# A change to a kernel

A Trainium2 kernel in raw Bass. Each change is traced through the code before it is run; then its result is given, and at the end why.

## The inputs

From the reference program:

~~~python
kernel_name = 'mk_lm_tower_d1_tok_ids768_r4_c03f96'
~~~

The reference program's inputs, by name, type and shape:

~~~text
x: int32 [8, 256]
mask_BS_f1_0: float32 [8, 256]
L0_tok_W3: float32 [64, 5, 3]
L0_tok_W5: float32 [64, 5, 5]
L0_tok_W7: float32 [64, 5, 7]
L0_tok_ln_gamma: float32 [192]
L0_tok_ln_beta: float32 [192]
L0_attn_Wq: float32 [192, 256]
L0_attn_Wk: float32 [192, 256]
L0_attn_Wv: float32 [192, 256]
L0_attn_Wo: float32 [256, 192]
L0_attn_Wg: float32 [192, 192]
L0_ffn_router_w: float32 [192, 8]
L0_ffn_w_gate: float32 [8, 192, 192]
L0_ffn_w_up: float32 [8, 192, 192]
L0_ffn_w_down: float32 [8, 192, 192]
L0_ffn_ws_gate: float32 [192, 768]
L0_ffn_ws_up: float32 [192, 768]
L0_ffn_ws_down: float32 [768, 192]
L0_ffn_sg_w: float32 [192, 1]
L0_ffn_sg_b: float32 [1]
~~~

## The kernel

This version passes the check below. Parts that the changes do not touch are left out, as marked.

~~~python
from contextlib import ExitStack
import concourse.bass as bass
import numpy as np
from concourse import mybir
F32 = mybir.dt.float32
F32R = mybir.dt.float32r
I32 = mybir.dt.int32
U32 = mybir.dt.uint32
ALU = mybir.AluOpType
AX = mybir.AxisListType
ACT = mybir.ActivationFunctionType
AX = mybir.AxisListType
P = 128
B, S, D = 8, 256, 192
TILES = B * S // P
GROUPS = 4
GT = TILES // GROUPS
GN = GT * P
D1 = D - P
HEADS, HD = 4, 64
TAPS, CLS = 7, 5
WIN = TAPS * CLS
EXPERTS, HID = 8, 192
SLOTS = 2 * TILES + EXPERTS - 1
LANES = 3
ROUNDS = SLOTS // LANES
SHARED = 768
HTILES = SHARED // P
CHUNK = 2 * HID
CHUNKS = EXPERTS + 2 * SHARED // CHUNK
ROUTER = 32
WIN_LO = 64
UROWS = WIN_LO + WIN
def pieces(xt, blocks, cols, tok):
    for a, b in ((0, 0), (0, 1), (1, 0), (2, 2), (2, 3)):
        yield xt[:, a, tok], blocks[:, b, cols]
def tower(nc, windows, classes, conv_w, tok_mask, gamma, beta, w_qk, w_vg, w_o, ident_in, w_gu, w_dn, w_sdn,
          w_router, gate_bias, counting, out):
    ctx = ExitStack()
    with ctx:
        def sb(name, shape, dt=F32):
            return ctx.enter_context(nc.sbuf_tensor(name, shape, dt))
        def sem(name):
            return ctx.enter_context(nc.semaphore(name))
        sorted_x = nc.dram_tensor("sorted_x", [SLOTS * P, D], F32, kind="Internal").ap()
        sorted_y = nc.dram_tensor("sorted_y", [SLOTS * P, D], F32, kind="Internal").ap()
        bank = [ctx.enter_context(nc.psum_tensor(f"bank{i}", [P, 512], F32)) for i in range(8)]
        h = sb("h", [P, TILES, D])
        ident = sb("ident", [P, P])
# ... lines 50 to 54 left out
        mean3 = sb("mean3", [P, TILES])
        rstd3 = sb("rstd3", [P, TILES])
        half_neg = sb("half_neg", [P, GT])
        zero = sb("zero", [P, D])
        wgu = sb("wgu", [P, 4, CHUNKS * CHUNK], F32R)
        stage = sb("stage", [P, LANES, 2, CHUNK])
        count = sb("count", [P, P + TILES + EXPERTS + SLOTS])
        below, steps = count[:, 0:P], count[:, P:P + TILES]
        desc, slot_no = count[:, P + TILES:P + TILES + EXPERTS], count[:, P + TILES + EXPERTS:]
        ones = sb("ones", [P, P])
        raw_r = sb("raw_r", [P, 2, ROUTER])
        wr = sb("wr", [P, 4, ROUTER], F32R)
# ... lines 67 to 73 left out
        def sa(name, shape, dt=F32):
            return early.enter_context(nc.sbuf_tensor(name, shape, dt))
# ... lines 76 to 100 left out
        recB = sa("recB", [P, GT, HEADS, HD])
        oT = sa("oT", [P, 2, GN])
        early.close()
        x3 = sb("x3", [P, TILES, D])
        x3t = sb("x3t", [P, 3, B * S], F32R)
        hid = sb("hid", [P, HTILES, GN])
        sg = sb("sg", [P, 2, GN])
        wdn = sb("wdn", [P, EXPERTS, 2, D])
        wsdn = sb("wsdn", [P, HTILES, D])
# ... lines 110 to 115 left out
        one = sb("one", [P, TILES, 1])
        alpha = sb("alpha", [P, 2, TILES])
        taken = sb("taken", [P, TILES, EXPERTS])
        run = sb("run", [P, 2, EXPERTS + TILES, EXPERTS])
# ... lines 120 to 123 left out
        expert = sb("expert", [1, SLOTS], I32)
        pos_f = sb("pos_f", [P, 2, TILES])
        pos = sb("pos", [P, 2, TILES], I32)
        xs = sb("xs", [P, 2, LANES, D])
        xst = sb("xst", [P, 3, LANES * P], F32R)
        sgs = sb("sgs", [P, LANES, HID])
        hs = sb("hs", [P, LANES, HID])
        hsT = sb("hsT", [P, 2, LANES * P])
        ys = sb("ys", [P, LANES, D])
        back = [x3, wgu[:, 0, 0:TILES * D].bitcast(F32).rearrange("p (t d) -> p t d", d=D)]
        s_win0 = sem("s_win0")
        s_win = sem("s_win")
        s_small = sem("s_small")
# ... lines 137 to 177 left out
        s_zx = sem("s_zx")
        s_wst = [sem(f"s_wst{j}") for j in range(LANES)]
        s_ghi = sem("s_ghi")
        s_glo = sem("s_glo")
        s_cst = sem("s_cst")
        s_wr = sem("s_wr")
        s_wdn = sem("s_wdn")
        s_x3 = sem("s_x3")
        s_T3 = sem("s_T3")
        s_hi3 = sem("s_hi3")
# ... lines 188 to 196 left out
        s_cnt = sem("s_cnt")
        s_pos = sem("s_pos")
        s_eid = sem("s_eid")
        s_scat = sem("s_scat")
        s_sgu = sem("s_sgu")
        s_sg = sem("s_sg")
        s_hid = sem("s_hid")
# ... lines 204 to 206 left out
        s_xT = sem("s_xT")
# ... lines 208 to 213 left out
        s_hTc = sem("s_hTc")
        s_dn = sem("s_dn")
        s_ys = sem("s_ys")
        s_st = [sem(f"s_st{j}") for j in range(LANES)]
        s_back = [sem(f"s_back{t}") for t in range(TILES)]
        s_sum = sem("s_sum")
        s_out = sem("s_out")
        def wait(eng, s, value):
            if not isinstance(value, int) or value > 0:
                eng.wait_ge(s, value)
        def wait_apart(eng, s, value):
            eng.wait_ge(s, value)
            eng.sem_inc(s_passed, 1)
        def down_bank(j):
            return bank[4][:, 0:D] if j == 2 else bank[7][:, j * D:(j + 1) * D]
        def gate_of(g, t):
            return gt[:, bass.ds(g % 2, 1), t, :]
        def tile_of(x, g, t):
            return x[:, bass.ds(g * GT + t, 1)]
        block = ctx.enter_context(nc.Block())
        @block.sync
        def _(sp):
            sp.dma_start(cls[:, :], classes).then_inc(s_small, 16)
            sp.dma_start(ids[:, 0, :], windows[:, 0:GN]).then_inc(s_win0, 16)
            sp.dma_start(raw_qk, w_qk).then_inc(s_aw, 16)
            sp.dma_start(raw_vg, w_vg).then_inc(s_aw, 16)
            sp.dma_start(wo[:, :, :], w_o).then_inc(s_idn, 16)
            sp.dma_start(ids[:, 1, :], windows[:, GN:2 * GN]).then_inc(s_win, 16)
            sp.dma_start(count[:, :], counting).then_inc(s_cst, 16)
            sp.dma_start(raw_r[:, :, :], w_router).then_inc(s_cst, 16)
            sp.dma_start(gb[:, :], gate_bias).then_inc(s_cst, 16)
            sp.wait_ge(s_const, 1)
            sp.dma_start(sorted_x.rearrange("(s p) d -> p s d", p=P),
                         zero[:, :].unsqueeze(1).to_broadcast([P, SLOTS, D])).then_inc(s_zx, 16)
            sp.wait_ge(s_wlo, 2)
            for g in range(GROUPS):
                if g in (1, 2):
                    sp.wait_ge(s_oh, g)
                    sp.wait_ge(s_win, 16 * g)
                    sp.dma_start(ids[:, (g + 1) % 2, :], windows[:, (g + 1) * GN:(g + 2) * GN]).then_inc(s_win, 16)
                for j in range(LANES):
                    if g:
                        sp.wait_ge(s_glo, LANES * (g - 1) + j + 1)
                    sp.dma_start(stage[:, j, :, :], w_gu[:, LANES * g + j, :, :]).then_inc(s_wst[j], 16)
            sp.wait_ge(s_pv, 8 * GROUPS)
            sp.dma_start(wsdn[:, :, :], w_sdn).then_inc(s_wdn, 16)
            sp.dma_start(wdn[:, :, :, :], w_dn).then_inc(s_wdn, 16)
            def load(i, odd):
                for j in range(LANES):
                    sp.dma_start(xs[:, odd, j, :], sorted_x[bass.ds((i * LANES + j) * P, P), :]
                                 ).then_inc(s_xl[odd * LANES + j], 16)
            def store(i):
                for j in range(LANES):
                    sp.wait_ge(s_ys, LANES * i + j + 1)
                    sp.dma_start(sorted_y[bass.ds((i * LANES + j) * P, P), :], ys[:, j, :]).then_inc(s_st[j], 16)
            sp.wait_ge(s_scat, 16 * 2 * TILES)
            load(0, 0)
            load(1, 1)
            sp.wait_ge(s_xT, 1)
            load(2, 0)
            with sp.Fori(0, (ROUNDS - 3) // 2) as n:
                for k in range(2):
                    sp.wait_ge(s_xT, 2 * n + k + 2)
                    load(2 * n + k + 3, 1 - k)
                    store(2 * n + k)
            for i in range(ROUNDS - 3, ROUNDS):
                store(i)
            for t in range(TILES):
                sp.wait_ge(s_sum, 2 * t + 2)
                sp.wait_ge(s_shr, t + 1)
                sp.dma_start(out[:, t * D:(t + 1) * D], h[:, t, :]).then_inc(s_out, 16)
            sp.wait_ge(s_out, 16 * TILES)
        @block.gpsimd
        def _(pool):
            pool.memset(zero[:, :], 0.0).then_inc(s_const, 1)
            pool.memset(half_neg[:, :], -0.5).then_inc(s_const, 1)
            pool.memset(qz[:, :, :], 0.0).then_inc(s_const, 1)
            def rsqrt(k, g):
                pool.wait_ge(s_ve[k], g + 1)
                out = rstd[:, k, :] if k < 2 else rstd3[:, bass.ds(g * GT, GT)]
                var = var_eps[:, k, :] if k < 2 else var_eps3[:, bass.ds(g * GT, GT)]
                pool.tensor_tensor(out, var, half_neg[:, :], ALU.pow).then_inc(s_rs[k], 1)
            def affine(g, n):
                wait_apart(pool, s_ev, 8 * g + n + 1)
                diag = sT[:, n % 4, :].rearrange("p (b q) -> p b q", q=P)[:, 0::2, :]
                pool.affine_select(out=diag, in_=diag, compare_op=ALU.is_ge, fill=0.0, base=0,
                                   pattern=[[0, 2], [1, P]], channel_multiplier=-1).then_inc(s_mask, 1)
            def low_chunk(g, j):
                pool.wait_ge(s_ghi, LANES * g + j + 1)
                at = bass.ds((LANES * g + j) * CHUNK, CHUNK)
                pool.tensor_tensor(wgu[:, 1::2, at], stage[:, j, :, :], wgu[:, 0::2, at].bitcast(F32),
                                   ALU.subtract).then_inc(s_glo, 1)
            def attention(g, before, more):
                if before:
                    for j in range(LANES):
                        low_chunk(g - 1, j)
                if more:
                    rsqrt(0, g + 1)
                for n in range(8):
                    affine(g, n)
                    if n == 3 and more:
                        rsqrt(1, g + 1)
                    if n == 4 and not more:
                        rsqrt(2, g - 1)
                if before and more:
                    rsqrt(2, g - 1)
            pool.wait_ge(s_const, 2)
            rsqrt(0, 0)
            pool.memset(vp[:, :, :, :], 1.0).then_inc(s_const, 1)
            pool.memset(ones[:, :], 1.0).then_inc(s_const, 1)
            pool.wait_ge(s_whi, 2)
            pool.tensor_tensor(wvg[:, 1::2, :], raw_vg, wvg[:, 0::2, :].bitcast(F32), ALU.subtract).then_inc(s_wlo, 1)
            rsqrt(1, 0)
            attention(0, False, True)
# ... lines 328 to 332 left out
            rsqrt(2, GROUPS - 1)
            pool.wait_ge(s_zx, 16)
            pool.wait_ge(s_pos, 1)
            for t in range(TILES):
                for k in range(2):
                    pool.indirect_dma_start(out=sorted_x, out_offset=bass.IndirectOffsetOnAxis(
                        ap=pos[:, k, t:t + 1].bitcast(U32), axis=0), in_=x3[:, t, :], in_offset=None,
                        bounds_check=SLOTS * P - 1, oob_is_err=True).then_inc(s_scat, 16)
            for j in range(LANES):
                pool.wait_ge(s_st[j], 16 * ROUNDS)
            for t in range(TILES):
                for k in range(2):
                    pool.indirect_dma_start(out=back[k][:, t, :], out_offset=None, in_=sorted_y,
                                            in_offset=bass.IndirectOffsetOnAxis(
                        ap=pos[:, k, t:t + 1].bitcast(U32), axis=0),
                        bounds_check=SLOTS * P - 1, oob_is_err=True).then_inc(s_back[t], 16)
        @block.scalar
        def _(act):
            act.dma_start(cw[:, :], conv_w).then_inc(s_small, 16)
# ... lines 352 to 355 left out
            def embed(g):
                for t in range(GT):
                    if t % 2 == 0:
                        act.wait_ge(s_conv, 2 * g + t // 2 + 1)
                    act.activation(emb[:, t, :], bank[t // 2][:, (t % 2) * D:(t % 2 + 1) * D], ACT.Copy,
                                   scale=msk[:, bass.ds(g * GT + t, 1)]).then_inc(s_emb, 1)
            def high(g):
                act.wait_ge(s_T, g + 1)
                act.activation(xt[:, 0, :], bank[0][:, :], ACT.Copy).then_inc(s_hi, 1)
                act.activation(xt[0:D1, 2, :], bank[1][0:D1, :], ACT.Copy).then_inc(s_hi, 1)
# ... lines 366 to 381 left out
            def high3(g):
                act.wait_ge(s_T3, g + 1)
                tok = slice(g * GN, (g + 1) * GN)
                act.activation(x3t[:, 0, tok], bank[0][:, :], ACT.Copy).then_inc(s_hi3, 1)
                act.activation(x3t[0:D1, 2, tok], bank[1][0:D1, :], ACT.Copy).then_inc(s_hi3, 1)
# ... lines 387 to 403 left out
            def numerators(g, hd):
                act.wait_ge(s_pv, 8 * g + 2 * hd + 2)
                act.activation(numden[:, hd, :], bank[6 + hd % 2][:, :], ACT.Copy).then_inc(s_nd, 1)
            def high_chunk(g, j):
                act.wait_ge(s_wst[j], 16 * g + 16)
                act.activation(wgu[:, 0::2, bass.ds((LANES * g + j) * CHUNK, CHUNK)], stage[:, j, :, :],
                               ACT.Copy).then_inc(s_ghi, 1)
            def attention(g, more):
                feature_parts(g)
                if more:
                    embed(g + 1)
                values_gates(g)
                heads(g, more)
# ... lines 417 to 432 left out
            def logits(g):
                act.wait_ge(s_lgT, g + 1)
                if g >= 2:
                    act.wait_ge(s_lg, g - 1)
                act.activation(lgT[:, g % 2, :], bank[6][0:ROUTER, :], ACT.Copy).then_inc(s_lgc, 1)
            def shared(g, first, behind):
                for m in range(first, behind):
                    act.wait_ge(s_sgu, HTILES * g + m + 1)
                    wait(act, s_hid, HTILES * g + m - 1)
                    act.activation(sg[:, m % 2, :], bank[2 + 2 * (m % 2)][:, :], ACT.Silu).then_inc(s_sg, 1)
# ... lines 443 to 451 left out
            act.activation(one[:, :, 0], lg[:, :, EXPERTS], ACT.Tanh, bias=half_gb[:, 0:1], scale=0.5).then_inc(s_exp, 1)
            shared(0, 4, HTILES)
            shared(1, 0, HTILES)
            shared(2, 0, 2)
            def high_rows(i):
                act.wait_ge(s_xT, i + 1)
                act.activation(xst[:, 0, :], bank[0][:, 0:LANES * P], ACT.Copy).then_inc(s_xhi, 1)
                act.activation(xst[0:D1, 2, :], bank[1][0:D1, 0:LANES * P], ACT.Copy).then_inc(s_xhi, 1)
            def gate(i, j):
                act.wait_ge(s_gu, LANES * i + j + 1)
                act.activation(sgs[:, j, :], bank[2 + j][:, 0:HID], ACT.Silu).then_inc(s_si, 1)
            def results(i):
                for j in range(LANES):
                    act.wait_ge(s_dn, LANES * i + (2, 2, 3)[j])
                    if not isinstance(i, int) or i:
                        act.wait_ge(s_st[j], 16 * i)
                    act.activation(ys[:, j, :], down_bank(j), ACT.Copy).then_inc(s_ys, 1)
            def round_(i, before, more):
                gate(i, 0)
                gate(i, 1)
                gate(i, 2)
                if more:
                    high_rows(i + 1)
                if before:
                    results(i - 1)
                act.wait_ge(s_hT, i + 1)
                act.activation(hsT[:, 0, :], bank[5][:, 0:LANES * P], ACT.Copy).then_inc(s_hTc, 1)
                act.activation(hsT[0:HID - P, 1, :], bank[6][0:HID - P, 0:LANES * P], ACT.Copy).then_inc(s_hTc, 1)
# ... lines 480 to 482 left out
                round_(i, True, True)
            round_(ROUNDS - 1, True, False)
            results(ROUNDS - 1)
            shared(2, 2, HTILES)
            shared(3, 0, HTILES)
        @block.vector
        def _(dve):
            def make_onehot(g):
                dve.tensor_scalar(onehot[:, :], ids[:, bass.ds(g % 2, 1), :].rearrange("p a n -> p (a n)"), cls[0:UROWS, 0:1], None,
                                  ALU.is_equal).then_inc(s_oh, 1)
            def statistics(k, g, src, eps):
                for t in range(GT):
                    dve.bn_stats(stat[:, k, t, :], src(t)).then_inc(s_bn[k], 1)
                wait_apart(dve, s_bn[k], g * GT + GT)
                for t in range(GT):
                    dve.bn_aggr(mv[:, k, t, :], stat[:, k, t, :]).then_inc(s_mv[k], 1)
                dve.wait_ge(s_mv[k], g * GT + GT)
                dve.tensor_scalar(var_eps[:, k, :] if k < 2 else var_eps3[:, bass.ds(g * GT, GT)], mv[:, k, :, 1], eps, None, ALU.add).then_inc(s_ve[k], 1)
                if k == 2:
                    dve.tensor_copy(mean3[:, bass.ds(g * GT, GT)], mv[:, k, :, 0]).then_inc(s_mean, 1)
            def embedding_norm(g, n):
                dve.wait_ge(s_rs[0], g + 1)
                for t in range(GT):
                    dve.scalar_tensor_tensor(out=emb[:, t, :], in0=emb[:, t, :], scalar=mv[:, 0, t, 0:1],
                                             in1=gam[:, :], op0=ALU.subtract, op1=ALU.mult).then_inc(s_gam, 1)
                for t in range(GT):
                    dve.wait_ge(s_gam, GT * g + t + 1)
                    dve.scalar_tensor_tensor(out=tile_of(h, g, t)[:, 0, :], in0=emb[:, t, :],
                                             scalar=rstd[:, 0, t:t + 1],
                                             in1=bet[:, :], op0=ALU.mult, op1=ALU.add).then_inc(s_h0, 1)
                wait_apart(dve, s_h0, GT * g + GT)
# ... lines 514 to 548 left out
            def residual(g):
                for t in range(GT):
                    dve.wait_ge(s_wo, 2 * g + t // 2 + 1)
                    b = bank[2 + t // 2]
                    gg = gate_of(g, t)[:, 0, :]
                    dve.scalar_tensor_tensor(out=gg, in0=gg, scalar=1.0,
                                             in1=b[:, (t % 2) * D:(t % 2 + 1) * D], op0=ALU.add,
                                             op1=ALU.mult).then_inc(s_wog, 1)
                for t in range(GT):
                    hh = tile_of(h, g, t)
                    dve.wait_ge(s_wog, 4 * g + t + 1)
                    dve.scalar_tensor_tensor(out=hh, in0=gate_of(g, t), scalar=0.5, in1=hh, op0=ALU.mult,
                                             op1=ALU.add).then_inc(s_res, 1)
            def normed3(g):
                dve.wait_ge(s_mean, g + 1)
                dve.wait_ge(s_rs[2], g + 1)
                for t in range(GT * g, GT * g + GT):
                    dve.tensor_scalar(x3[:, t, :], h[:, t, :], mean3[:, t:t + 1], rstd3[:, t:t + 1], ALU.subtract,
                                      ALU.mult).then_inc(s_x3, 1)
            def low3(g):
                dve.wait_ge(s_hi3, 2 * g + 2)
                tok = slice(g * GN, (g + 1) * GN)
                dve.tensor_tensor(x3t[:, 1, tok], bank[0][:, :], x3t[:, 0, tok].bitcast(F32),
                                  ALU.subtract).then_inc(s_lo3, 1)
                dve.tensor_tensor(x3t[D1:P, 2, tok], bank[1][0:D1, :], x3t[0:D1, 2, tok].bitcast(F32),
                                  ALU.subtract).then_inc(s_lo3, 1)
            def logits(g):
                dve.wait_ge(s_lg, g + 1)
# ... lines 577 to 579 left out
            def shared_hidden(g, m):
                dve.wait_ge(s_sg, HTILES * g + m + 1)
                dve.tensor_tensor(hid[:, m, :], bank[3 + 2 * (m % 2)][:, :], sg[:, m % 2, :],
                                  ALU.mult).then_inc(s_hid, 1)
            def attention(g, before, more):
                if more:
                    dve.wait_ge(s_win, 16 * g + 16)
                    make_onehot(g + 1)
                features(g, 0)
                if before:
                    reciprocals(g - 1)
                features(g, 1)
                if before:
                    divide(g - 1)
                if more:
                    wait_apart(dve, s_emb, GT * (g + 2))
                    statistics(0, g + 1, lambda t: emb[:, t, :], 1e-12)
                if not more:
                    normed3(0)
                if before:
                    residual(g - 1)
                if not more:
                    normed3(1)
                if more:
                    embedding_norm(g + 1, 0)
                    statistics(1, g + 1, lambda t: tile_of(h, g + 1, t)[:, 0, :], 1e-5)
                    normed(g + 1)
                    low(g + 1)
                if before:
                    wait_apart(dve, s_res, GT * g)
                    statistics(2, g - 1, lambda t: tile_of(h, g - 1, t)[:, 0, :], 1e-5)
# ... lines 611 to 623 left out
            dve.tensor_tensor(wqk[:, 1::2, :], raw_qk[:, :, :], wqk[:, 0::2, :].bitcast(F32),
                              ALU.subtract).then_inc(s_wlo, 1)
            normed(0)
            low(0)
            dve.wait_ge(s_const, 5)
            attention(0, False, True)
            with dve.Fori(1, GROUPS - 1) as g:
                attention(g, True, True)
            dve.wait_ge(s_wr, 2)
            dve.tensor_tensor(wr[:, 1::2, :], raw_r[:, :, :], wr[:, 0::2, :].bitcast(F32), ALU.subtract).then_inc(s_wr, 1)
            attention(GROUPS - 1, True, False)
            low3(0)
# ... lines 636 to 653 left out
            def step(ins):
                chain[0] += 1
                ins.then_inc(s_r, 1)
                dve.wait_ge(s_r, chain[0])
# ... lines 658 to 715 left out
            step(dve.tensor_reduce(expert_f[:, :, 0], at_slot[:, :, :], AX.X, ALU.add))
            dve.tensor_scalar(expert[:, :], expert_f[:, :, 0], float(EXPERTS - 1), None, ALU.min).then_inc(s_eid, 1)
            def add_shared(g):
                for t in range(GT):
                    if t % 2 == 0:
                        dve.wait_ge(s_sdn, 2 * g + t // 2 + 1)
                    n = GT * g + t
                    dve.scalar_tensor_tensor(out=h[:, n, :], in0=bank[6 + t // 2][:, (t % 2) * D:(t % 2 + 1) * D],
                                             scalar=alpha[:, 0, n:n + 1], in1=h[:, n, :], op0=ALU.mult,
                                             op1=ALU.add).then_inc(s_shr, 1)
            add_shared(0)
            for m in range(HTILES):
                shared_hidden(1, m)
            add_shared(1)
            for m in range(2):
                shared_hidden(2, m)
            def low_rows(i):
                dve.wait_ge(s_xhi, 2 * i + 2)
                dve.tensor_tensor(xst[:, 1, :], bank[0][:, 0:LANES * P], xst[:, 0, :].bitcast(F32),
                                  ALU.subtract).then_inc(s_xlo, 1)
                dve.tensor_tensor(xst[D1:P, 2, :], bank[1][0:D1, 0:LANES * P], xst[0:D1, 2, :].bitcast(F32),
                                  ALU.subtract).then_inc(s_xlo, 1)
            def round_(i, more):
                for j in range(LANES):
                    dve.wait_ge(s_si, LANES * i + j + 1)
                    dve.tensor_tensor(hs[:, j, :], bank[2 + j][:, HID:2 * HID], sgs[:, j, :],
                                      ALU.mult).then_inc(s_hs, 1)
                if more:
                    low_rows(i + 1)
            low_rows(0)
            with dve.Fori(0, ROUNDS - 1) as i:
                round_(i, True)
            round_(ROUNDS - 1, False)
            def add_routed(t):
                dve.wait_ge(s_back[t], 32)
                for k in range(2):
                    if k:
                        dve.wait_ge(s_sum, 2 * t + 1)
                    dve.scalar_tensor_tensor(out=h[:, t, :], in0=back[k][:, t, :], scalar=gates[:, k, t:t + 1],
                                             in1=h[:, t, :], op0=ALU.mult, op1=ALU.add).then_inc(s_sum, 1)
            added = 0
            for g, m, upto in [(2, 2, 0), (2, 3, 0), (2, 4, 1), (2, 5, 4)] + \
                    [(3, m, n) for m, n in enumerate((6, 8, 10, 11, 13, TILES))]:
                shared_hidden(g, m)
                for t in range(added, upto):
                    add_routed(t)
                added = upto
                if m == HTILES - 1:
                    if g == GROUPS - 1:
                        dve.wait_ge(s_sum, 2 * TILES)
                    add_shared(g)
        @block.tensor
        def _(pe):
            def embed(g):
                pe.wait_ge(s_oh, g + 1)
                wait(pe, s_lo, 2 * g)
                for t in range(GT):
                    mm = pe.matmul(bank[t // 2][:, (t % 2) * D:(t % 2 + 1) * D], onehot[:, t * P:(t + 1) * P],
                                   cwr[:, :], start=True, stop=True)
                    if t % 2:
                        mm.then_inc(s_conv, 1)
            def transposes(g):
                pe.wait_ge(s_xn, GT * g + GT)
                for t in range(GT):
                    pe.transpose(bank[0][:, t * P:(t + 1) * P], xn[:, t, 0:P], ident[:, :])
                for t in range(GT):
                    mm = pe.transpose(bank[1][0:D1, t * P:(t + 1) * P], xn[:, t, P:D], ident[:, :])
                mm.then_inc(s_T, 1)
            def scores(g, n):
                hd, b = n // 2, n % 2
                if n >= 2:
                    pe.wait_ge(s_ev, 8 * g + n - 1)
                if n % 4 == 0:
                    pe.wait_ge(s_phi, 6 * g + (3 if n == 0 else 6))
                for kt in range(2):
                    o = b * S + kt * P
                    mm = pe.matmul(bank[4 + n % 2][:, kt * S:kt * S + S - kt * P], kphi[:, hd // 2, o:o + P],
                                   qz[:, hd, o:b * S + S], start=True, stop=True)
                mm.then_inc(s_sc, 1)
# ... lines 795 to 851 left out
            def transposes3(g):
                pe.wait_ge(s_x3, GT * g + GT)
                wait(pe, s_lo3, 2 * g)
                for t in range(GT):
                    pe.transpose(bank[0][:, t * P:(t + 1) * P], x3[:, g * GT + t, 0:P], ident[:, :])
                for t in range(GT):
                    mm = pe.transpose(bank[1][0:D1, t * P:(t + 1) * P], x3[:, g * GT + t, P:D], ident[:, :])
                mm.then_inc(s_T3, 1)
# ... lines 860 to 872 left out
            def counts():
                pe.wait_ge(s_taken, 1)
                m = taken[:, :, :].rearrange("p t e -> p (t e)")
                pe.matmul(bank[0][:, 0:P], below, m, start=True, stop=True)
                pe.matmul(bank[0][:, P:2 * P], ones[:, :], m, start=True, stop=True).then_inc(s_cnt, 1)
            def shared_up(g, m):
                if not isinstance(g, int) or g or m >= 2:
                    pe.wait_ge(s_hid, HTILES * g + m - 1)
                for k in range(2):
                    c = EXPERTS * CHUNK + k * SHARED + m * P
                    for n, (x, w) in enumerate(pieces(x3t, wgu, slice(c, c + P), bass.ds(g * GN, GN))):
                        mm = pe.matmul(bank[2 + 2 * (m % 2) + k][:, :], w, x, start=n == 0, stop=n == 4)
                mm.then_inc(s_sgu, 1)
            def shared_down(g):
                pe.wait_ge(s_hid, HTILES * g + HTILES)
                wait(pe, s_shr, GT * g)
                for t in range(GT):
                    for m in range(HTILES):
                        mm = pe.matmul(bank[6 + t // 2][:, (t % 2) * D:(t % 2 + 1) * D], hid[:, m, t * P:(t + 1) * P],
                                       wsdn[:, m, :], start=m == 0, stop=m == HTILES - 1)
                    if t % 2:
                        mm.then_inc(s_sdn, 1)
            def attention(g, before, more):
                keys_queries(g, 0)
                if before:
                    denominators(g - 1)
                keys_queries(g, 1)
                if more:
                    embed(g + 1)
                if before:
                    spread(g - 1)
                values_gates(g)
                if before:
                    output(g - 1, False)
                for n in range(8):
                    scores(g, n)
                    if n == 6 and more:
                        transposes(g + 1)
                    if n in (2, 4) and not more:
                        transposes3(n // 2 - 1)
                    if n >= 2:
                        if n == 2:
                            pe.wait_ge(s_vg, 12 * g + 12)
                        weighted(g, n - 2)
                weighted(g, 6)
                weighted(g, 7)
# ... lines 919 to 950 left out
            shared_up(0, 5)
            pe.wait_ge(s_lgv, GROUPS)
            counts()
            pe.wait_ge(s_wdn, 32)
            shared_down(0)
            for m in range(HTILES):
                shared_up(1, m)
            shared_down(1)
            for m in range(2):
                shared_up(2, m)
            def rows(i, odd, pair):
                for j in range(LANES):
                    pe.wait_ge(s_xl[odd * LANES + j], 16 * pair + 16)
                for j in range(LANES):
                    pe.transpose(bank[0][:, j * P:(j + 1) * P], xs[:, odd, j, 0:P], ident[:, :])
                for j in range(LANES):
                    mm = pe.transpose(bank[1][0:D1, j * P:(j + 1) * P], xs[:, odd, j, P:D], ident[:, :])
                mm.then_inc(s_xT, 1)
            def expert_of(i, j):
                return pe.value_load(expert[0:1, bass.ds(LANES * i + j, 1)], min_val=0, max_val=EXPERTS - 1)
# ... lines 971 to 980 left out
            def turn(i):
                for j in range(LANES):
                    pe.wait_ge(s_hs, LANES * i + j + 1)
                    pe.transpose(bank[5][:, j * P:(j + 1) * P], hs[:, j, 0:P], ident[:, :])
                    mm = pe.transpose(bank[6][0:HID - P, j * P:(j + 1) * P], hs[:, j, P:HID], ident[:, :])
                mm.then_inc(s_hT, 1)
            def down(i, more):
                for j in range(LANES):
                    e = expert_of(i, j)
                    if j == 0:
                        pe.wait_ge(s_hTc, 2 * i + 2)
                    if j == 2 and more:
                        pe.wait_ge(s_hs, LANES * (i + 1) + 3)
                    for k, r in ((0, P), (1, HID - P)):
                        mm = pe.matmul(down_bank(j), hsT[0:r, k, j * P:(j + 1) * P],
                                       wdn[0:r, bass.ds(e, 1), k, :].rearrange("p a d -> p (a d)"), start=k == 0, stop=k == 1)
                    mm.then_inc(s_dn, 1)
            def round_(i, before, more, odd, pair):
                up(i, 0)
                up(i, 1)
                if more:
                    rows(i + 1, odd, pair)
                up(i, 2)
                if before:
                    down(i - 1, True)
                turn(i)
            pe.wait_ge(s_hid, 2 * HTILES + 2)
            pe.wait_ge(s_eid, 1)
            rows(0, 0, 0)
            round_(0, False, True, 1, 0)
# ... lines 1011 to 1013 left out
            round_(ROUNDS - 2, True, True, 0, (ROUNDS - 1) // 2)
            round_(ROUNDS - 1, True, False, 0, 0)
            down(ROUNDS - 1, False)
            for g in (2, 3):
                for m in range(2 if g == 2 else 0, HTILES):
                    if (g, m) == (2, 3):
                        pe.wait_ge(s_ys, SLOTS)
                    shared_up(g, m)
                shared_down(g)
def lay_out(x, mask, W3, W5, W7, gamma, beta, Wq, Wk, Wv, Wo, Wg, router_w, w_gate, w_up, w_down, ws_gate,
            ws_up, ws_down, sg_w, sg_b):
    half = TAPS // 2
    padded = np.full((B, S + 2 * half), -1, x.dtype)
    padded[:, half:half + S] = x
    windows = np.stack([padded[:, k:k + S].reshape(-1) for k in range(TAPS) for _ in range(CLS)])
    conv = np.zeros((TAPS, CLS, D), W3.dtype)
    for n, w in enumerate((W3, W5, W7)):
        k = w.shape[2]
        conv[half - k // 2:half + k // 2 + 1, :, 64 * n:64 * n + 64] = w.transpose(2, 1, 0)
    classes = np.zeros((P, 1), np.float32)
    for lo in (0, WIN_LO):
        classes[lo:lo + WIN, 0] = np.tile(np.arange(CLS), TAPS)
    def doubled(w, pad):
        return np.concatenate([w, np.full((WIN_LO - WIN, w.shape[1]), pad, w.dtype), w])
    def twice(w):
        return np.ascontiguousarray(np.stack([w[:P], np.concatenate([w[P:], w[P:]])], axis=1))
    qk = np.concatenate([Wk[:, :P], Wq[:, :P], Wk[:, P:], Wq[:, P:]], axis=1)
    vg = np.concatenate([Wv, Wg], axis=1)
    gu = np.concatenate([w_gate, w_up], axis=2).transpose(1, 0, 2).reshape(D, EXPERTS * CHUNK)
    gu = np.concatenate([gu, ws_gate, ws_up], axis=1)
    dn = np.zeros((P, EXPERTS, 2, D), w_down.dtype)
    dn[:, :, 0] = w_down[:, :P].transpose(1, 0, 2)
    dn[:HID - P, :, 1] = w_down[:, P:].transpose(1, 0, 2)
    router = np.zeros((D, ROUTER), router_w.dtype)
    router[:, :EXPERTS] = router_w
    router[:, EXPERTS:EXPERTS + 1] = sg_w
    counting = np.concatenate([np.triu(np.ones((P, P)), 1)] + [
        np.broadcast_to(row, (P, len(row))) for row in
        (np.arange(TILES) * P, np.arange(EXPERTS, 0, -1), np.arange(SLOTS))], axis=1).astype(np.float32)
    return {
        "windows": doubled(windows, -1), "classes": classes, "conv_w": doubled(conv.reshape(WIN, D), 0),
        "tok_mask": np.ascontiguousarray(mask.reshape(TILES, P).T),
        "gamma": np.ascontiguousarray(np.broadcast_to(gamma, (P, D))),
        "beta": np.ascontiguousarray(np.broadcast_to(beta, (P, D))),
        "w_qk": twice(qk), "w_vg": twice(vg),
        "w_o": np.ascontiguousarray(Wo.reshape(2, P, D).transpose(1, 0, 2)),
        "ident_in": np.eye(P, dtype=np.float32),
        "w_gu": np.ascontiguousarray(twice(gu).reshape(P, 2, CHUNKS, CHUNK).transpose(0, 2, 1, 3)),
        "w_dn": dn, "w_sdn": np.ascontiguousarray(ws_down.reshape(HTILES, P, D).transpose(1, 0, 2)),
        "w_router": twice(router), "gate_bias": np.ascontiguousarray(np.broadcast_to(sg_b, (P, 1))),
        "counting": counting,
    }
_ORDER = ["x", "mask_BS_f1_0", "L0_tok_W3", "L0_tok_W5", "L0_tok_W7", "L0_tok_ln_gamma", "L0_tok_ln_beta",
# ... lines 1067 to 1069 left out
def kernel(**inputs):
# ... lines 1071 to 1074 left out
    args = [nc.dram_tensor(f"{name}_dram", a.shape, mybir.dt.from_np(a.dtype), kind="ExternalInput").ap()
            for name, a in arrays.items()]
    out = nc.dram_tensor("out_dram", (P, TILES * D), F32, kind="ExternalOutput").ap()
# ... lines 1078 to 1082 left out
~~~

## The check

Each version is built for the chip and then run in the instruction-level simulator with its race detector on. The run must end, and the outputs must be finite and agree with the reference within bounds. A version can fail by a data race, a semaphore race, a deadlock, NaN or inf, wrong values, a read of memory that it has not written, or a refusal by the build. The simulator fills memory that was never written with NaN and refuses most reads of bytes that still belong to an earlier tile.

## Change 1, to the kernel above

~~~diff
--- before.py
+++ after.py
@@ -42,8 +42,8 @@
             return ctx.enter_context(nc.sbuf_tensor(name, shape, dt))
         def sem(name):
             return ctx.enter_context(nc.semaphore(name))
-        sorted_x = nc.dram_tensor("sorted_x", [SLOTS * P, D], F32, kind="Internal").ap()
-        sorted_y = nc.dram_tensor("sorted_y", [SLOTS * P, D], F32, kind="Internal").ap()
+        sorted_x = nc.dram_tensor("sorted_x", [SLOTS * P, D + 1], F32, kind="Internal").ap()
+        routed = nc.dram_tensor("routed", [1 + 2 * TILES * P, D], F32, kind="Internal").ap()
         bank = [ctx.enter_context(nc.psum_tensor(f"bank{i}", [P, 512], F32)) for i in range(8)]
         h = sb("h", [P, TILES, D])
         ident = sb("ident", [P, P])
@@ -55,12 +55,14 @@
         mean3 = sb("mean3", [P, TILES])
         rstd3 = sb("rstd3", [P, TILES])
         half_neg = sb("half_neg", [P, GT])
-        zero = sb("zero", [P, D])
+        zero = sb("zero", [P, D + 1])
         wgu = sb("wgu", [P, 4, CHUNKS * CHUNK], F32R)
         stage = sb("stage", [P, LANES, 2, CHUNK])
-        count = sb("count", [P, P + TILES + EXPERTS + SLOTS])
+        count = sb("count", [P, P + 2 * TILES + EXPERTS + SLOTS])
         below, steps = count[:, 0:P], count[:, P:P + TILES]
-        desc, slot_no = count[:, P + TILES:P + TILES + EXPERTS], count[:, P + TILES + EXPERTS:]
+        desc, slot_no = count[:, P + TILES:P + TILES + EXPERTS], \
+            count[:, P + TILES + EXPERTS:P + TILES + EXPERTS + SLOTS]
+        token_no = count[:, P + TILES + EXPERTS + SLOTS:]
         ones = sb("ones", [P, P])
         raw_r = sb("raw_r", [P, 2, ROUTER])
         wr = sb("wr", [P, 4, ROUTER], F32R)
@@ -101,7 +103,7 @@
         recB = sa("recB", [P, GT, HEADS, HD])
         oT = sa("oT", [P, 2, GN])
         early.close()
-        x3 = sb("x3", [P, TILES, D])
+        x3 = sb("x3", [P, TILES, D + 1])
         x3t = sb("x3t", [P, 3, B * S], F32R)
         hid = sb("hid", [P, HTILES, GN])
         sg = sb("sg", [P, 2, GN])
@@ -124,13 +126,15 @@
         expert = sb("expert", [1, SLOTS], I32)
         pos_f = sb("pos_f", [P, 2, TILES])
         pos = sb("pos", [P, 2, TILES], I32)
-        xs = sb("xs", [P, 2, LANES, D])
+        xs = sb("xs", [P, 2, LANES, D + 1])
+        dest_f = sb("dest_f", [P, 2, LANES])
+        dest = sb("dest", [P, 2, LANES], I32)
         xst = sb("xst", [P, 3, LANES * P], F32R)
         sgs = sb("sgs", [P, LANES, HID])
         hs = sb("hs", [P, LANES, HID])
         hsT = sb("hsT", [P, 2, LANES * P])
         ys = sb("ys", [P, LANES, D])
-        back = [x3, wgu[:, 0, 0:TILES * D].bitcast(F32).rearrange("p (t d) -> p t d", d=D)]
+        back = [wgu[:, k, 0:TILES * D].bitcast(F32).rearrange("p (t d) -> p t d", d=D) for k in range(2)]
         s_win0 = sem("s_win0")
         s_win = sem("s_win")
         s_small = sem("s_small")
@@ -181,6 +185,7 @@
         s_glo = sem("s_glo")
         s_cst = sem("s_cst")
         s_wr = sem("s_wr")
+        s_wsdn = sem("s_wsdn")
         s_wdn = sem("s_wdn")
         s_x3 = sem("s_x3")
         s_T3 = sem("s_T3")
@@ -197,7 +202,11 @@
         s_cnt = sem("s_cnt")
         s_pos = sem("s_pos")
         s_eid = sem("s_eid")
-        s_scat = sem("s_scat")
+        s_scat0 = sem("s_scat0")
+        s_scat1 = sem("s_scat1")
+        s_no = sem("s_no")
+        s_kept = sem("s_kept")
+        s_dest = sem("s_dest")
         s_sgu = sem("s_sgu")
         s_sg = sem("s_sg")
         s_hid = sem("s_hid")
@@ -214,8 +223,8 @@
         s_hTc = sem("s_hTc")
         s_dn = sem("s_dn")
         s_ys = sem("s_ys")
-        s_st = [sem(f"s_st{j}") for j in range(LANES)]
-        s_back = [sem(f"s_back{t}") for t in range(TILES)]
+        s_st = sem("s_st")
+        s_back = [sem(f"s_back{g}") for g in range(GROUPS)]
         s_sum = sem("s_sum")
         s_out = sem("s_out")
         def wait(eng, s, value):
@@ -244,7 +253,7 @@
             sp.dma_start(gb[:, :], gate_bias).then_inc(s_cst, 16)
             sp.wait_ge(s_const, 1)
             sp.dma_start(sorted_x.rearrange("(s p) d -> p s d", p=P),
-                         zero[:, :].unsqueeze(1).to_broadcast([P, SLOTS, D])).then_inc(s_zx, 16)
+                         zero[:, :].unsqueeze(1).to_broadcast([P, SLOTS, D + 1])).then_inc(s_zx, 16)
             sp.wait_ge(s_wlo, 2)
             for g in range(GROUPS):
                 if g in (1, 2):
@@ -256,28 +265,28 @@
                         sp.wait_ge(s_glo, LANES * (g - 1) + j + 1)
                     sp.dma_start(stage[:, j, :, :], w_gu[:, LANES * g + j, :, :]).then_inc(s_wst[j], 16)
             sp.wait_ge(s_pv, 8 * GROUPS)
-            sp.dma_start(wsdn[:, :, :], w_sdn).then_inc(s_wdn, 16)
+            sp.dma_start(wsdn[:, :, :], w_sdn).then_inc(s_wsdn, 16)
             sp.dma_start(wdn[:, :, :, :], w_dn).then_inc(s_wdn, 16)
             def load(i, odd):
                 for j in range(LANES):
                     sp.dma_start(xs[:, odd, j, :], sorted_x[bass.ds((i * LANES + j) * P, P), :]
                                  ).then_inc(s_xl[odd * LANES + j], 16)
-            def store(i):
-                for j in range(LANES):
-                    sp.wait_ge(s_ys, LANES * i + j + 1)
-                    sp.dma_start(sorted_y[bass.ds((i * LANES + j) * P, P), :], ys[:, j, :]).then_inc(s_st[j], 16)
-            sp.wait_ge(s_scat, 16 * 2 * TILES)
+            sp.wait_ge(s_scat0, 16 * TILES)
+            sp.wait_ge(s_scat1, 16 * TILES)
             load(0, 0)
             load(1, 1)
-            sp.wait_ge(s_xT, 1)
+            sp.wait_ge(s_kept, 1)
             load(2, 0)
             with sp.Fori(0, (ROUNDS - 3) // 2) as n:
                 for k in range(2):
-                    sp.wait_ge(s_xT, 2 * n + k + 2)
+                    sp.wait_ge(s_kept, 2 * n + k + 2)
                     load(2 * n + k + 3, 1 - k)
-                    store(2 * n + k)
-            for i in range(ROUNDS - 3, ROUNDS):
-                store(i)
+            sp.wait_ge(s_st, 16 * SLOTS)
+            for g in range(GROUPS):
+                for k in range(2):
+                    row = 1 + (k * GROUPS + g) * GN
+                    sp.dma_start(back[k][:, g * GT:(g + 1) * GT, :],
+                                 routed[row:row + GN, :].rearrange("(t p) d -> p t d", p=P)).then_inc(s_back[g], 16)
             for t in range(TILES):
                 sp.wait_ge(s_sum, 2 * t + 2)
                 sp.wait_ge(s_shr, t + 1)
@@ -333,19 +342,23 @@
             rsqrt(2, GROUPS - 1)
             pool.wait_ge(s_zx, 16)
             pool.wait_ge(s_pos, 1)
-            for t in range(TILES):
-                for k in range(2):
+            for k in range(2):
+                pool.wait_ge(s_no, k + 1)
+                for t in range(TILES):
                     pool.indirect_dma_start(out=sorted_x, out_offset=bass.IndirectOffsetOnAxis(
                         ap=pos[:, k, t:t + 1].bitcast(U32), axis=0), in_=x3[:, t, :], in_offset=None,
-                        bounds_check=SLOTS * P - 1, oob_is_err=True).then_inc(s_scat, 16)
-            for j in range(LANES):
-                pool.wait_ge(s_st[j], 16 * ROUNDS)
-            for t in range(TILES):
+                        bounds_check=SLOTS * P - 1, oob_is_err=True).then_inc((s_scat0, s_scat1)[k], 16)
+            def store(i, odd):
+                wait_apart(pool, s_dest, i + 1)
+                for j in range(LANES):
+                    wait_apart(pool, s_ys, LANES * i + j + 1)
+                    pool.indirect_dma_start(out=routed, out_offset=bass.IndirectOffsetOnAxis(
+                        ap=dest[:, odd, j:j + 1].bitcast(U32), axis=0), in_=ys[:, j, :], in_offset=None,
+                        bounds_check=2 * TILES * P, oob_is_err=True).then_inc(s_st, 16)
+            with pool.Fori(0, ROUNDS // 2) as n:
                 for k in range(2):
-                    pool.indirect_dma_start(out=back[k][:, t, :], out_offset=None, in_=sorted_y,
-                                            in_offset=bass.IndirectOffsetOnAxis(
-                        ap=pos[:, k, t:t + 1].bitcast(U32), axis=0),
-                        bounds_check=SLOTS * P - 1, oob_is_err=True).then_inc(s_back[t], 16)
+                    store(2 * n + k, k)
+            store(ROUNDS - 1, 0)
         @block.scalar
         def _(act):
             act.dma_start(cw[:, :], conv_w).then_inc(s_small, 16)
@@ -452,7 +465,7 @@
             act.activation(one[:, :, 0], lg[:, :, EXPERTS], ACT.Tanh, bias=half_gb[:, 0:1], scale=0.5).then_inc(s_exp, 1)
             shared(0, 4, HTILES)
             shared(1, 0, HTILES)
-            shared(2, 0, 2)
+            shared(2, 0, HTILES)
             def high_rows(i):
                 act.wait_ge(s_xT, i + 1)
                 act.activation(xst[:, 0, :], bank[0][:, 0:LANES * P], ACT.Copy).then_inc(s_xhi, 1)
@@ -461,10 +474,10 @@
                 act.wait_ge(s_gu, LANES * i + j + 1)
                 act.activation(sgs[:, j, :], bank[2 + j][:, 0:HID], ACT.Silu).then_inc(s_si, 1)
             def results(i):
+                if not isinstance(i, int) or i:
+                    act.wait_ge(s_st, 16 * LANES * i)
                 for j in range(LANES):
                     act.wait_ge(s_dn, LANES * i + (2, 2, 3)[j])
-                    if not isinstance(i, int) or i:
-                        act.wait_ge(s_st[j], 16 * i)
                     act.activation(ys[:, j, :], down_bank(j), ACT.Copy).then_inc(s_ys, 1)
             def round_(i, before, more):
                 gate(i, 0)
@@ -483,7 +496,6 @@
                 round_(i, True, True)
             round_(ROUNDS - 1, True, False)
             results(ROUNDS - 1)
-            shared(2, 2, HTILES)
             shared(3, 0, HTILES)
         @block.vector
         def _(dve):
@@ -563,7 +575,7 @@
                 dve.wait_ge(s_mean, g + 1)
                 dve.wait_ge(s_rs[2], g + 1)
                 for t in range(GT * g, GT * g + GT):
-                    dve.tensor_scalar(x3[:, t, :], h[:, t, :], mean3[:, t:t + 1], rstd3[:, t:t + 1], ALU.subtract,
+                    dve.tensor_scalar(x3[:, t, 0:D], h[:, t, :], mean3[:, t:t + 1], rstd3[:, t:t + 1], ALU.subtract,
                                       ALU.mult).then_inc(s_x3, 1)
             def low3(g):
                 dve.wait_ge(s_hi3, 2 * g + 2)
@@ -596,10 +608,9 @@
                     statistics(0, g + 1, lambda t: emb[:, t, :], 1e-12)
                 if not more:
                     normed3(0)
+                    normed3(1)
                 if before:
                     residual(g - 1)
-                if not more:
-                    normed3(1)
                 if more:
                     embedding_norm(g + 1, 0)
                     statistics(1, g + 1, lambda t: tile_of(h, g + 1, t)[:, 0, :], 1e-5)
@@ -629,6 +640,8 @@
             attention(0, False, True)
             with dve.Fori(1, GROUPS - 1) as g:
                 attention(g, True, True)
+            dve.wait_ge(s_cst, 48)
+            dve.tensor_copy(x3[:, :, D], token_no).then_inc(s_no, 1)
             dve.wait_ge(s_wr, 2)
             dve.tensor_tensor(wr[:, 1::2, :], raw_r[:, :, :], wr[:, 0::2, :].bitcast(F32), ALU.subtract).then_inc(s_wr, 1)
             attention(GROUPS - 1, True, False)
@@ -724,46 +737,50 @@
                                              scalar=alpha[:, 0, n:n + 1], in1=h[:, n, :], op0=ALU.mult,
                                              op1=ALU.add).then_inc(s_shr, 1)
             add_shared(0)
-            for m in range(HTILES):
-                shared_hidden(1, m)
-            add_shared(1)
-            for m in range(2):
-                shared_hidden(2, m)
-            def low_rows(i):
+            dve.wait_ge(s_scat0, 16 * TILES)
+            dve.tensor_scalar(x3[:, :, D], x3[:, :, D], float(TILES * P), None, ALU.add).then_inc(s_no, 1)
+            for g in (1, 2):
+                for m in range(HTILES):
+                    shared_hidden(g, m)
+                add_shared(g)
+            def low_rows(i, odd):
                 dve.wait_ge(s_xhi, 2 * i + 2)
+                dve.tensor_copy(dest_f[:, odd, :], xs[:, odd, :, D]).then_inc(s_kept, 1)
                 dve.tensor_tensor(xst[:, 1, :], bank[0][:, 0:LANES * P], xst[:, 0, :].bitcast(F32),
                                   ALU.subtract).then_inc(s_xlo, 1)
                 dve.tensor_tensor(xst[D1:P, 2, :], bank[1][0:D1, 0:LANES * P], xst[0:D1, 2, :].bitcast(F32),
                                   ALU.subtract).then_inc(s_xlo, 1)
-            def round_(i, more):
+            def round_(i, more, odd):
+                dve.wait_ge(s_kept, i + 1)
+                if not isinstance(i, int) or i >= 2:
+                    dve.wait_ge(s_st, 16 * LANES * (i - 1))
+                dve.tensor_copy(dest[:, odd, :], dest_f[:, odd, :]).then_inc(s_dest, 1)
                 for j in range(LANES):
                     dve.wait_ge(s_si, LANES * i + j + 1)
                     dve.tensor_tensor(hs[:, j, :], bank[2 + j][:, HID:2 * HID], sgs[:, j, :],
                                       ALU.mult).then_inc(s_hs, 1)
                 if more:
-                    low_rows(i + 1)
-            low_rows(0)
-            with dve.Fori(0, ROUNDS - 1) as i:
-                round_(i, True)
-            round_(ROUNDS - 1, False)
+                    low_rows(i + 1, 1 - odd)
+            low_rows(0, 0)
+            round_(0, True, 0)
+            round_(1, True, 1)
+            with dve.Fori(1, ROUNDS // 2) as n:
+                for k in range(2):
+                    round_(2 * n + k, True, k)
+            round_(ROUNDS - 1, False, 0)
             def add_routed(t):
-                dve.wait_ge(s_back[t], 32)
+                dve.wait_ge(s_back[t // GT], 32)
                 for k in range(2):
                     if k:
                         dve.wait_ge(s_sum, 2 * t + 1)
                     dve.scalar_tensor_tensor(out=h[:, t, :], in0=back[k][:, t, :], scalar=gates[:, k, t:t + 1],
                                              in1=h[:, t, :], op0=ALU.mult, op1=ALU.add).then_inc(s_sum, 1)
-            added = 0
-            for g, m, upto in [(2, 2, 0), (2, 3, 0), (2, 4, 1), (2, 5, 4)] + \
-                    [(3, m, n) for m, n in enumerate((6, 8, 10, 11, 13, TILES))]:
-                shared_hidden(g, m)
-                for t in range(added, upto):
+            for m in range(HTILES):
+                shared_hidden(GROUPS - 1, m)
+                for t in {2: range(0, 4), 3: range(4, 8), 4: range(8, 12), 5: range(12, TILES)}.get(m, ()):
                     add_routed(t)
-                added = upto
-                if m == HTILES - 1:
-                    if g == GROUPS - 1:
-                        dve.wait_ge(s_sum, 2 * TILES)
-                    add_shared(g)
+            dve.wait_ge(s_sum, 2 * TILES)
+            add_shared(GROUPS - 1)
         @block.tensor
         def _(pe):
             def embed(g):
@@ -908,8 +925,8 @@
                     scores(g, n)
                     if n == 6 and more:
                         transposes(g + 1)
-                    if n in (2, 4) and not more:
-                        transposes3(n // 2 - 1)
+                    if n in (2, 5) and not more:
+                        transposes3(n // 3)
                     if n >= 2:
                         if n == 2:
                             pe.wait_ge(s_vg, 12 * g + 12)
@@ -951,13 +968,13 @@
             shared_up(0, 5)
             pe.wait_ge(s_lgv, GROUPS)
             counts()
-            pe.wait_ge(s_wdn, 32)
+            pe.wait_ge(s_wsdn, 16)
             shared_down(0)
-            for m in range(HTILES):
-                shared_up(1, m)
-            shared_down(1)
-            for m in range(2):
-                shared_up(2, m)
+            for g in (1, 2):
+                for m in range(HTILES):
+                    shared_up(g, m)
+                shared_down(g)
+            pe.wait_ge(s_wdn, 16)
             def rows(i, odd, pair):
                 for j in range(LANES):
                     pe.wait_ge(s_xl[odd * LANES + j], 16 * pair + 16)
@@ -1004,7 +1021,6 @@
                 if before:
                     down(i - 1, True)
                 turn(i)
-            pe.wait_ge(s_hid, 2 * HTILES + 2)
             pe.wait_ge(s_eid, 1)
             rows(0, 0, 0)
             round_(0, False, True, 1, 0)
@@ -1014,12 +1030,11 @@
             round_(ROUNDS - 2, True, True, 0, (ROUNDS - 1) // 2)
             round_(ROUNDS - 1, True, False, 0, 0)
             down(ROUNDS - 1, False)
-            for g in (2, 3):
-                for m in range(2 if g == 2 else 0, HTILES):
-                    if (g, m) == (2, 3):
-                        pe.wait_ge(s_ys, SLOTS)
-                    shared_up(g, m)
-                shared_down(g)
+            for m in range(HTILES):
+                if m == 1:
+                    pe.wait_ge(s_ys, SLOTS)
+                shared_up(GROUPS - 1, m)
+            shared_down(GROUPS - 1)
 def lay_out(x, mask, W3, W5, W7, gamma, beta, Wq, Wk, Wv, Wo, Wg, router_w, w_gate, w_up, w_down, ws_gate,
             ws_up, ws_down, sg_w, sg_b):
     half = TAPS // 2
@@ -1049,7 +1064,8 @@
     router[:, EXPERTS:EXPERTS + 1] = sg_w
     counting = np.concatenate([np.triu(np.ones((P, P)), 1)] + [
         np.broadcast_to(row, (P, len(row))) for row in
-        (np.arange(TILES) * P, np.arange(EXPERTS, 0, -1), np.arange(SLOTS))], axis=1).astype(np.float32)
+        (np.arange(TILES) * P, np.arange(EXPERTS, 0, -1), np.arange(SLOTS))]
+        + [1 + np.arange(TILES * P).reshape(TILES, P).T], axis=1).astype(np.float32)
     return {
         "windows": doubled(windows, -1), "classes": classes, "conv_w": doubled(conv.reshape(WIN, D), 0),
         "tok_mask": np.ascontiguousarray(mask.reshape(TILES, P).T),
~~~

### Trace

1. The hunks, in order.
- DRAM: `sorted_x` rows grow to D+1 = 193 columns; `sorted_y` becomes `routed`, [4097, 192].
- SBUF: `zero`, `count`, `x3` and `xs` grow; `token_no`, `dest_f`, `dest` are new; both `back` views lie in `wgu` planes 0 and 1.
- Semaphores: `s_wsdn`, `s_scat0/1`, `s_no`, `s_kept`, `s_dest`; a single `s_st`; `s_back` per group.
- SP: no stores; loads gated by `s_kept`; eight plain loads of `routed`.
- Pool: scatters split by k; stores become indirect scatters into `routed`.
- ACT: shared group 2 moves before the rounds; `results` waits on the joint `s_st`.
- DVE: `normed3(1)` moves before `residual`; the token number goes into `x3` column 192; new dest copies; groups 1, 2 run before the rounds.
- PE: `transposes3(1)` at n = 5; group 2 before the rounds; wait moves from `wdn` to `wsdn`.
- Host: `counting` gains 16 columns.

2. Constants: TILES = 16, SLOTS = 39, ROUNDS = 13, GN = 512. `count` is 128+32+8+39 = 207 wide; the host supplies 128+16+8+39+16 = 207. `1 + arange(2048).reshape(16,128).T` gives `token_no[p,t] = 1+128t+p`. For k = 1, 2048 is added, so the largest row is 4096, equal to `bounds_check=2 * TILES * P`. The reload starts at `1 + (k*4+g)*512` with `(t p) d -> p t d`, which gives the same row. All values are exact in fp32. Rows 1..4096 are each written once; padding rows carry 0 and go to row 0, which nothing reads.

3. Is the number in `x3` in time for each scatter? The copy waits `s_cst` 48 (three DMAs of 16, the full count). Pool waits `s_no` 1 for k = 0. DVE waits `s_scat0` 256, exactly 16 scatters, before adding 2048; only then `s_no` becomes 2 and k = 1 starts. The DVE read-after-write on that column is closed through pool's `s_no` wait and the scatter completion. `normed3` now writes `0:D` only, so it does not erase the number. Pool needs nothing from DVE between, so this wait ends.

4. Does the column write damage an early buffer? `x3` is allocated after `early.close()`, so it overlays `sa` buffers; the column touches 16 places over 12,352 bytes before `attention(3)`. The allocation lines 76 to 100 are left out, so the overlapped names cannot be listed. Buffers of the embedding stage (`ids`, `onehot`, `emb`, `xn`) finish in `attention(2)`, as `make_onehot(3)` and `normed(3)` are there. The passing code writes tiles 0..3 in `attention(3)` already, but not the later tiles. The same doubt covers `normed3(1)` before `residual(2)`. No printed line shows a conflict; this remains an open risk.

5. `normed3(1)` inputs: group 1's residual and statistics ran in `attention(2)`; `rsqrt(2, 1)` is in pool's `attention(2)`. Satisfied. `transposes3(1)` waits `s_lo3` 2, given by `low3(0)` after DVE's `attention(3)`. That part of DVE depends on group 2's output, which PE issues before the scores loop. Scores(5) needs `s_ev` through n = 3. `heads` is left out, so the ACT position of `high3(1)` is unseen; moving the transpose later by one score is not shown to block it.

6. Group 2 before the rounds. `shared_down(1)` waits `s_hid` 12 and `s_shr` 4; `shared_down(2)` waits `s_hid` 18 and `s_shr` 8. DVE runs hidden(1), add(1), hidden(2), add(2), ACT shared(2) in step. The removed `s_hid` 14 wait is covered by 18 in `shared_down(2)`. Banks 6 and 7, read by `add_shared(2)`, are next written by `turn(0)` and `down(0)`; `turn` waits `s_hs`, whose increment comes after those DVE reads in a strict FIFO. `wsdn` and `wdn` each have one DMA on their own semaphore, waited at 16.

7. Loads. `load(2,0)` waits `s_kept` 1, `load(3,1)` waits 2, the last, `load(12,0)`, waits 11. `s_kept` i+1 follows `s_xhi`, which follows `s_xT`, so both PE's transposes and the dest copy have finished with that half. The copy's DMA data is ordered through PE's `s_xl` wait, `s_xT` and `s_xhi`. Rounds on DVE: 0, 1, the loop 2..11, then 12; parities match.

8. Can `s_st` be met by different increments? `results(i)` waits 48i; store(i) needs `s_ys` from that same `results(i)`. So when 48i is reached, exactly stores 0..i-1 have completed. DVE round i waits 48(i-1), before reusing `dest[odd]` last read by store i-2; store i-1 cannot have started below that count. Middle trip i = 6: DVE needs 240, stores 0..4. Store 4 needs `down(4)` on PE in round 5, whose `s_hs` 18 came from DVE round 5, already done. No cycle. Last: store(12) needs `s_dest` 13 and `s_ys` 39; SP then waits 624 = 16·39.

9. Three stores of one round all may write row 0 of `routed`, unordered, and one DMA may name it many times. The Trainium skill's DMA page warns that a repeated scatter index keeps one writer's data. The value is unread, so results survive; SP's reads start at row 1. Does the race detector object? The passing code already issues 32 unwaited indirect scatters into `sorted_x`, but those rows are distinct, so it does not close the question: a detector that resolves rows could report a write-write race. The kernel's lines do not decide that.

10. Reuse of `wgu`: `back[0:2]` use columns 0..3071, exactly the eight experts' chunks; the shared weights start at 3072. SP's reload follows `s_st` 624, hence `s_ys`, `s_dn` and all expert matmuls. Each `s_back[g]` counts two DMAs, waited at 32. Clean.

11. Tail. `shared_up(3,0)` uses banks 2 and 3, free after `turn(12)` waited `s_hs` 39. m = 1 uses banks 4 and 5, and PE waits `s_ys` 39 there. `add_shared(3)` waits `s_sum` 32; tiles 8..11 got their shared part before the rounds, separated by many waits. `out` still needs both counts. ACT, DVE and PE all process group 3, m = 0..5, in one order.

12. The tensors' own bytes grow by 4+64+64+24+24+24 = 204; the full sum cannot be formed. New copies are legal: fp32 SBUF operands on DVE, int32 output as `pos` needs too.

13. Weighing: the riskiest new access is the indirect store into `routed`, ordered for its readers by `sp.wait_ge(s_st, 16 * SLOTS)`. Two residual risks remain: a reported race on row 0, and the unseen overlay under `x3`. No definite fault follows from the printed lines, so a pass is expected.

Verdict before the run: it passes the check (chance of passing: 66 in 100).

### Result

The version failed with a data race.

~~~text
RaceCondition: Single-core race (core 0)
WRITE(routed) without proper synchronization with prior op WRITE(routed) that updates s_st to 320, but this WRITE only waited on s_st >= 288. Both are SDMA packets (numbered per (queue, engine) ring, over the whole run, in the order their producers registered them): prior is packets on SWDGE queue 0 (qPoolDynamic) engines 8,9,10,11,12,13,14,15 (#51 on engine 0); current is packets on SWDGE queue 0 (qPoolDynamic) engines 14,15 (#52 on engine 0): the two DMAs spray these bytes over their engines differently (or the simulator does not know which engine moves which byte of one of them, as for a DM [cut]
Prior Instruction I-560 :  PL DMACopy out=[dt.float32@routed_set:[[192, 4097], [1, 192]]] in=[dt.float32@ys_set+192:[[576, 128], [1, 192]], dt.uint32@dest_set+1:[[6, 128], [1, 1]], R[Pool_val_4096_558]] queue=qPoolDynamic mode=Copy oob_is_err=True cce_op=AluOpType.bypass single_packet=False ant_dge_precooked=False  update:S[s_st]+=16
Current Instruction I-567 :  PL DMACopy out=[dt.float32@routed_set:[[192, 4097], [1, 192]]] in=[dt.float32@ys_set+384:[[576, 128], [1, 192]], dt.uint32@dest_set+2:[[6, 128], [1, 1]], R[Pool_val_4096_565]] queue=qPoolDynamic mode=Copy oob_is_err=True cce_op=AluOpType.bypass single_packet=False ant_dge_precooked=False  update:S[s_st]+=16
~~~

## Trying a fix

Step 9 found it: padding rows of one round share row 0 of `routed`. The prior write, raising `s_st` to 320, is store 6, lane 1; the current one is lane 2, ordered only after `s_st` 288 = 48·6. The message is cut. Each lane needs its predecessor's completion.

~~~diff
--- before.py
+++ after.py
@@ -353,4 +353,6 @@
                 for j in range(LANES):
                     wait_apart(pool, s_ys, LANES * i + j + 1)
+                    if j:
+                        wait_apart(pool, s_st, 16 * (LANES * i + j))
                     pool.indirect_dma_start(out=routed, out_offset=bass.IndirectOffsetOnAxis(
                         ap=dest[:, odd, j:j + 1].bitcast(U32), axis=0), in_=ys[:, j, :], in_offset=None,
~~~

Lanes 1 and 2 now wait for every earlier store; lane 0 is already ordered through `s_ys` and the `s_st` wait in `results`. Round 6, lane 2 waits 16·20 = 320. The counted stores depend on no later store, so no cycle arises, and no space is added. The remaining risk is a fault in the rounds after 6 or the tail that the first stop hid; the trace's counts there agree. Chance of passing: 85 in 100.

The patched version passed the check.

The run confirms that ordering a round's stores by completion ends the reported race, and that no later fault was hidden; the patched version was not run on a chip. The patch cures the fault between stores but adds more order than needed: stores without padding wait too, so the overlap of a round's three stores is given up. "Each lane needs its predecessor's completion" is too strong: a separate dump row for each lane would also do. Repeats of row 0 inside one store remain.

## Why change 1 failed

The deciding rule, from the message and the check's list, is that two DMAs that write the same bytes need a completion wait between them, whether or not anything reads those bytes. The Trainium skill's DMA page says that nothing orders DMAs across the 16 engines, so issuing both from Pool's queue is not enough.

The shared bytes are row 0: rows 1 to 4096 have one writer each, while 39 · 128 = 4992 slot rows leave 896 padding rows that carry 0. Before the change, the stores of a round went to separate blocks of `sorted_y`, padding included.

On a chip, harm is not expected (not run): the reload starts at row 1, so row 0 is never read. Only the checker objects.

The trace in hindsight. Step 9 reached the very pair ("Three stores of one round all may write row 0 of `routed`, unordered") and then left it: "The kernel's lines do not decide that." Step 13 turned the open question into a pass. What was assumed is that a location nobody reads might be excused. The check lists a data race as a failure of its own, beside wrong values; in the failing version `store` has no wait on `s_st`.

Step 2 had already dismissed padding with "row 0, which nothing reads", which settles values but not ordering. Counting the padding rows would have shown how many writers that row has.



The doubts of steps 4 and 5, the overlay under `x3` and the unseen place of `high3(1)`, concern lines that the patched version keeps; its simulator run showed no fault there. Step 4 also misstates the first kernel: its `attention(3)` writes not only tiles 0..3 of `x3` but, through `normed3(1)` after `residual(2)`, tiles 4..7 as well.

To carry over. When indirect stores are given a shared dump row for padding, check whether two of them can be in flight at once: two unordered writes to one row are a race for this detector even if nothing reads the row; separate dump rows or a completion wait between the stores would cure it.
